# A change to a kernel

A Trainium2 kernel in Tile. Each change is traced through the code before it is run; then its result is given, and at the end why.

## The reference

~~~python
import numpy as np
import jax
import jax.numpy as jnp
def _softmax(x, axis=-1):
    return jax.nn.softmax(x, axis=axis)
def _gelu(x):
    return jax.nn.gelu(x, approximate=True)
def _silu(x):
    return jax.nn.silu(x)
def _sigmoid(x):
    return jax.nn.sigmoid(x)
def _layernorm(x, axis=-1, eps=1e-05):
    m = jnp.mean(x, axis=axis, keepdims=True)
    v = jnp.var(x, axis=axis, keepdims=True)
    return (x - m) / jnp.sqrt(v + eps)
def _scatter_add(tgt, idx, src, axis=0):
    return tgt.at[idx].add(src)
def _segment_sum(src, seg, n):
    return jax.ops.segment_sum(src, seg, n)
kernel_name = 'mk_gnn_ffn_d1_gnn_r8_8e7c6c'
def setup_inputs(seed: int=0):
    np.random.seed(seed)
    _w = jnp.asarray
    def _rec_inputs():
        import jax
        import jax.numpy as jnp
        _gk = jax.random.key(seed)
        x = -0.0002117 + 1 * jax.random.normal(jax.random.fold_in(_gk, 1), (6250, 256), jnp.float32)
        src = jax.random.randint(jax.random.fold_in(_gk, 2), (100000,), 0, 6250, jnp.int32)
        dst = jnp.minimum((6250 * jax.random.uniform(jax.random.fold_in(_gk, 3), (100000,)) ** 2.0).astype(jnp.int32), 49999)
        _o = jnp.argsort(dst, stable=True)
        src = src[_o]
        dst = dst[_o]
        edge_attr_2 = jax.random.uniform(jax.random.fold_in(_gk, 11), (100000, 2), jnp.float32, 0.0, 1)
        return (x, src, dst, edge_attr_2)
    x, src, dst, edge_attr_2 = _rec_inputs()
    def _L0_gnn_setup():
        import jax, jax.numpy as jnp
        import numpy as np
        N_NODES = 12500
        N_EDGES = 200000
        IN_FEATS = 256
        OUT_FEATS = 64
        NUM_HEADS = 4
        key = jax.random.key(seed)
        k_h, k_adj, k_dir, k_wf, k_wr, k_af = jax.random.split(key, 6)
        h = jax.random.normal(k_h, (N_NODES, IN_FEATS), dtype=jnp.float32)
        adj = jax.random.randint(k_adj, (2, N_EDGES), 0, N_NODES, dtype=jnp.int64)
        bit = jax.random.randint(k_dir, (N_EDGES,), 0, 2).astype(jnp.float32)
        direction = jnp.stack([bit, 1.0 - bit], axis=1)
        s_w = float(np.sqrt(6.0 / (IN_FEATS + OUT_FEATS)))
        s_a = float(np.sqrt(6.0 / (NUM_HEADS + OUT_FEATS)))
        W_forward = jax.random.uniform(k_wf, (OUT_FEATS, IN_FEATS), jnp.float32, -s_w, s_w)
        W_reverse = jax.random.uniform(k_wr, (OUT_FEATS, IN_FEATS), jnp.float32, -s_w, s_w)
        attn_forward = jax.random.uniform(k_af, (1, NUM_HEADS, OUT_FEATS), jnp.float32, -s_a, s_a)
        return {'h': h, 'adj': adj, 'direction': direction, 'W_forward': W_forward, 'W_reverse': W_reverse, 'attn_forward': attn_forward}
    _L0_gnn_all = _L0_gnn_setup()
    _L0_gnn_in = {k: v for k, v in _L0_gnn_all.items() if k in ('W_forward', 'W_reverse', 'attn_forward')}
    del _L0_gnn_all
    def _L0_ffn_setup():
        import math
        import jax, jax.numpy as jnp
        import numpy as np
        CAPACITY_FACTOR = 1.25
        key = jax.random.key(seed)
        ks = jax.random.split(key, 5)
        B, L, D, F, E = (8, 1024, 256, 1024, 8)
        h = jax.random.normal(ks[0], (B, L, D), dtype=jnp.float32)
        gate_w = jax.random.normal(ks[1], (D, E), dtype=jnp.float32) * 0.02
        gate_b = jnp.zeros((E,), dtype=jnp.float32)
        w1 = jax.random.normal(ks[2], (E, D, F), dtype=jnp.float32) * (1.0 / math.sqrt(D))
        b1 = jnp.zeros((E, F), dtype=jnp.float32)
        w2 = jax.random.normal(ks[3], (E, F, D), dtype=jnp.float32) * (1.0 / math.sqrt(F))
        b2 = jnp.zeros((E, D), dtype=jnp.float32)
        return {'h': h, 'gate_w': gate_w, 'gate_b': gate_b, 'w1': w1, 'b1': b1, 'w2': w2, 'b2': b2}
    _L0_ffn_all = _L0_ffn_setup()
    _L0_ffn_in = {k: v for k, v in _L0_ffn_all.items() if k in ('gate_w', 'gate_b', 'w1', 'b1', 'w2', 'b2')}
    del _L0_ffn_all
    return {'x': x, 'src': src, 'dst': dst, 'edge_attr_2': edge_attr_2, 'L0_gnn_W_forward': _L0_gnn_in['W_forward'], 'L0_gnn_W_reverse': _L0_gnn_in['W_reverse'], 'L0_gnn_attn_forward': _L0_gnn_in['attn_forward'], 'L0_ffn_gate_w': _L0_ffn_in['gate_w'], 'L0_ffn_gate_b': _L0_ffn_in['gate_b'], 'L0_ffn_w1': _L0_ffn_in['w1'], 'L0_ffn_b1': _L0_ffn_in['b1'], 'L0_ffn_w2': _L0_ffn_in['w2'], 'L0_ffn_b2': _L0_ffn_in['b2']}
def reference(x, src, dst, edge_attr_2, L0_gnn_W_forward, L0_gnn_W_reverse, L0_gnn_attn_forward, L0_ffn_gate_w, L0_ffn_gate_b, L0_ffn_w1, L0_ffn_b1, L0_ffn_w2, L0_ffn_b2):
    import jax
    import jax.numpy as jnp
    def _L0_gnn_ref(h, adj, direction, W_forward, W_reverse, attn_forward):
        import jax, jax.numpy as jnp
        import numpy as np
        N_NODES = 12500
        N_EDGES = 200000
        IN_FEATS = 256
        OUT_FEATS = 64
        NUM_HEADS = 4
        N = h.shape[0]
        H = attn_forward.shape[1]
        h_fwd = h @ W_forward.T
        h_rev = h @ W_reverse.T
        src, dst = (adj[0], adj[1])
        messages = h_fwd[src] * direction[:, 0:1] + h_rev[src] * direction[:, 1:2]
        scores = jnp.einsum('ef,hf->eh', messages, attn_forward[0])
        scores = jax.nn.leaky_relu(scores, negative_slope=0.2)
        exp_scores = jnp.exp(scores - scores.max(axis=0, keepdims=True))
        sum_exp = jax.ops.segment_sum(exp_scores, dst, num_segments=N)
        norm = exp_scores / (sum_exp[dst] + 1e-10)
        outs = [jax.ops.segment_sum(messages * norm[:, hd:hd + 1], dst, num_segments=N) for hd in range(H)]
        out = jnp.stack(outs, axis=1)
        return out.reshape(N, -1)
    def _L0_ffn_ref(h, gate_w, gate_b, w1, b1, w2, b2):
        import math
        import jax, jax.numpy as jnp
        import numpy as np
        CAPACITY_FACTOR = 1.25
        B, L, D = h.shape
        E = gate_w.shape[1]
        T = B * L
        C = max(1, math.ceil(CAPACITY_FACTOR * T / E))
        x = h.reshape(T, D)
        logits = x @ gate_w + gate_b
        probs = jax.nn.softmax(logits, axis=-1)
        idx = jnp.argmax(probs, axis=-1)
        prb = jnp.take_along_axis(probs, idx[:, None], axis=1)[:, 0]
        one_hot = jax.nn.one_hot(idx, E, dtype=jnp.float32)
        pos = (jnp.cumsum(one_hot, axis=0) * one_hot).sum(-1).astype(jnp.int32) - 1
        kept = pos < C
        pos_safe = jnp.where(kept, pos, C)
        buf = jnp.zeros((E, C, D), dtype=h.dtype).at[idx, pos_safe].set(x, mode='drop')
        hmid = jax.nn.relu(jnp.einsum('ecd,edf->ecf', buf, w1) + b1[:, None, :])
        ybuf = jnp.einsum('ecf,efd->ecd', hmid, w2) + b2[:, None, :]
        pos_g = jnp.minimum(pos, C - 1)
        y_tok = ybuf[idx, pos_g] * (prb * kept)[:, None]
        y = y_tok.reshape(B, L, D)
        y = jnp.nan_to_num(y, nan=0.0, posinf=10000.0, neginf=-10000.0)
        return y
    edge_index = jnp.stack([src, dst])
    x = x + _L0_gnn_ref(_layernorm(x, axis=-1), edge_index, edge_attr_2, L0_gnn_W_forward, L0_gnn_W_reverse, L0_gnn_attn_forward)
    x = x + _L0_ffn_ref(_layernorm(x, axis=-1)[None], L0_ffn_gate_w, L0_ffn_gate_b, L0_ffn_w1, L0_ffn_b1, L0_ffn_w2, L0_ffn_b2)[0]
    return x
~~~

## The kernel

This version passes the check below. Parts that the changes do not touch are left out, as marked.

~~~python
from contextlib import ExitStack
import concourse.bass as bass
import concourse.tile as tile
from concourse import mybir
from concourse._compat import with_exitstack
from concourse.masks import make_identity
F32 = mybir.dt.float32
I32 = mybir.dt.int32
AF = mybir.ActivationFunctionType
OP = mybir.AluOpType
AX = mybir.AxisListType
P = 128
# ... lines 13 to 31 left out
):
    nc = tc.nc
    N, D = x.shape
    NE = src.shape[0]
    _, H, O = attn.shape
    E, _, FF = w1.shape
    DC, FC = D // P, FF // P
    EPS = 1e-5
    CAP = max(1, -((-5 * N) // (4 * E)))
    CH = 7
    NT = -(-N // P)
    NCK = NT // CH
# ... lines 44 to 53 left out
    ACC = H * O + H
# ... lines 55 to 57 left out
    NSLOT = E * CAP
    const = ctx.enter_context(tc.tile_pool(name="const", bufs=1))
    wpool = ctx.enter_context(tc.tile_pool(name="wexp", bufs=2))
    dram = ctx.enter_context(tc.tile_pool(name="dram", bufs=1, space=bass.MemoryType.DRAM))
    ident = const.tile([P, P], F32, name="ident")
    make_identity(nc, ident)
    before = const.tile([P, P], F32, name="before")
# ... lines 65 to 75 left out
    zeros = const.tile([P, 1024], F32, name="zeros")
# ... lines 77 to 79 left out
    nc.gpsimd.affine_select(out=big, in_=big, compare_op=OP.is_gt, fill=-1e30, base=P - 1,
                            pattern=[[0, 1]], channel_multiplier=-1)
    node_tab = dram.tile([N, ROW], F32, name="node_tab")
    tabs = [dram.tile([TROWS, ACC], F32, name=f"tab{k}") for k in range(NTAB)]
    buf = dram.tile([NSLOT + NT * P, D], F32, name="buf")
    ybuf = dram.tile([NSLOT + 1, D], F32, name="ybuf")
# ... lines 86 to 92 left out
    def load_nodes(t, c):
        r0 = c * CH * P
# ... lines 95 to 98 left out
        r1 = (NT - 1) * P
        nc.sync.dma_start(t[:, :CH - 1, :], x[r0:r1, :].rearrange("(n p) d -> p n d", p=P))
        nc.sync.dma_start(t[:LAST, CH - 1, :], x[r1:N, :])
    def store_nodes(to, t, c):
        r0 = c * CH * P
# ... lines 104 to 106 left out
        r1 = (NT - 1) * P
# ... lines 108 to 129 left out
    with tc.tile_pool(name="p1", bufs=2) as p1, \
            tc.tile_pool(name="ps1", bufs=2, space=bass.MemoryType.PSUM) as ps1:
# ... lines 132 to 166 left out
    ep = edges.enter_context(tc.tile_pool(name="edges", bufs=1))
# ... lines 168 to 187 left out
    nc.gpsimd.iota(tri, pattern=[[0, 1]], base=TRASH, channel_multiplier=1)
# ... lines 189 to 196 left out
    with tc.tile_pool(name="p2", bufs=4) as p2:
        for g, (j0, j1) in enumerate(groups):
            n = j1 - j0
            gt = p2.tile([P, G, ROW], F32, name="gt")
            for j in range(j0, j1):
                nc.gpsimd.indirect_dma_start(
                    out=gt[:, j - j0, :], out_offset=None, in_=node_tab,
                    in_offset=bass.IndirectOffsetOnAxis(ap=srci[:, j:j + 1], axis=0))
# ... lines 205 to 218 left out
    with tc.tile_pool(name="p3", bufs=2) as p3, \
            tc.tile_pool(name="ps3", bufs=2, space=bass.MemoryType.PSUM) as ps3:
# ... lines 221 to 227 left out
        for g, (j0, j1) in enumerate(groups):
# ... lines 229 to 264 left out
            for i in range(n):
# ... lines 266 to 269 left out
                nc.gpsimd.indirect_dma_start(
                    out=tabs[(j0 + i) % NTAB],
                    out_offset=bass.IndirectOffsetOnAxis(ap=idx[:, i:i + 1], axis=0),
                    in_=r, in_offset=None, compute_op=OP.add)
    edges.close()
    late = ctx.enter_context(tc.tile_pool(name="late", bufs=1))
    x2 = [late.tile([P, CH, D], F32, name=f"x2_{c}") for c in range(NCK)]
# ... lines 277 to 284 left out
    nc.sync.dma_start(gb, bass.AP(tensor=gate_b.tensor, offset=gate_b.offset, ap=[[0, P], [1, E]]))
# ... lines 286 to 289 left out
    base = late.tile([P, E], F32, name="base")
    nc.vector.tensor_scalar(base, rank, -float(CAP), float(CAP * E), op0=OP.mult, op1=OP.add)
    ij = late.tile([P, NT], I32, name="ij")
    nc.gpsimd.iota(ij, pattern=[[P, NT]], base=NSLOT, channel_multiplier=1)
    own = late.tile([P, NT], F32, name="own")
# ... lines 295 to 298 left out
    with tc.tile_pool(name="p4", bufs=2) as p4, \
            tc.tile_pool(name="ps4", bufs=2, space=bass.MemoryType.PSUM) as ps4:
        for c in range(NCK):
            n0, n1 = c * CH, (c + 1) * CH
            r0 = n0 * P
# ... lines 304 to 318 left out
            h = p4.tile([P, CH, D], F32, name="h2", bufs=3)
# ... lines 320 to 342 left out
            prob = p4.tile([P, CH], F32, name="prob")
# ... lines 344 to 360 left out
            has = p4.tile([P, CH], F32, name="has")
# ... lines 362 to 370 left out
            for n in range(CH):
                put = nc.gpsimd.indirect_dma_start(
                    out=buf,
                    out_offset=bass.IndirectOffsetOnAxis(ap=to_put[:, n0 + n:n0 + n + 1], axis=0),
# ... lines 375 to 378 left out
    with tc.tile_pool(name="p5", bufs=2) as p5, \
            tc.tile_pool(name="ps5", bufs=2, space=bass.MemoryType.PSUM) as ps5:
# ... lines 381 to 387 left out
        nc.sync.dma_start(b2b, bass.AP(tensor=b2.tensor, offset=b2.offset, ap=[[0, P], [D, E], [1, D]]))
        half = -(-CAP // 2)
        spans = [(0, half), (half, CAP)]
        rows = [(r, min(r + P, CAP)) for r in range(0, CAP, P)]
        for e in range(E):
# ... lines 393 to 397 left out
            for q in range(0, len(rows), 2):
                pt = ps5.tile([P, DC, 2 * P], F32, name="pt5")
                for i, (a, b) in enumerate(rows[q:q + 2]):
                    xe = p5.tile([P, D], F32, name="xe", bufs=8)
# ... lines 402 to 420 left out
                py = ps5.tile([P, D], F32, name="py")
# ... lines 422 to 431 left out
    with tc.tile_pool(name="p6", bufs=2) as p6:
        for c in range(NCK):
            t = p6.tile([P, CH, D], F32, name="yt")
            for n in range(CH):
                j = c * CH + n
                yg = p6.tile([P, D], F32, name="yg", bufs=4)
                nc.gpsimd.indirect_dma_start(
                    out=yg, out_offset=None, in_=ybuf,
                    in_offset=bass.IndirectOffsetOnAxis(ap=to_get[:, j:j + 1], axis=0))
                nc.scalar.activation(t[:, n, :], yg, AF.Copy, scale=weight[:, j:j + 1])
            fin = p6.tile([P, CH, D], I32, name="fin")
# ... lines 443 to 466 left out
):
    nc = tc.nc
    N, D = x.shape
    NE = src.shape[0]
    _, H, O = attn.shape
    E, _, FF = w1.shape
    DC, FC = D // P, FF // P
    EPS = 1e-5
    CAP = max(1, -((-5 * N) // (4 * E)))
    CH = 7
    NT = -(-N // P)
    NCK = NT // CH
# ... lines 479 to 482 left out
    ACC = H * O + H
    ET = -(-NE // P)
    EFULL = NE // P
    EREST = NE - EFULL * P
    EB = -(-ET // P)
    GB = 12
    def tiles_of(n, sign):
        u = (n / N) ** 0.5
# ... lines 491 to 500 left out
    TROWS = N + P - 1
    PASS = (256, 256, 256, 256)
    NP = len(PASS)
    SM = max(PASS)
    OFF = [sum(PASS[:p]) for p in range(NP + 1)]
    TOT = OFF[NP]
    NSLOT = E * TOT
    CK = 4
    chunks = [list(range(t, min(t + CK, NT))) for t in range(1, NT, CK)] + [[0]]
# ... lines 510 to 512 left out
    flags = ctx.enter_context(tc.tile_pool(name="flags", bufs=1))
    bad_i = flags.tile([1, 1], I32, name="bad_i")
    dram = ctx.enter_context(tc.tile_pool(name="dram", bufs=1, space=bass.MemoryType.DRAM))
    node_tab = dram.tile([N, ROW], F32, name="node_tab")
# ... lines 517 to 523 stand in the diff
    wpool = fast.enter_context(tc.tile_pool(name="wexp", bufs=2))
    ident = const.tile([P, P], F32, name="ident")
    make_identity(nc, ident)
    upto = const.tile([P, P], F32, name="upto")
    nc.gpsimd.memset(upto, 1.0)
    nc.gpsimd.affine_select(out=upto, in_=upto, compare_op=OP.is_ge, fill=0.0, base=0,
                            pattern=[[1, P]], channel_multiplier=-1)
    first_row = const.tile([P, P], F32, name="first_row")
    nc.gpsimd.memset(first_row, 1.0)
    nc.gpsimd.affine_select(out=first_row, in_=first_row, compare_op=OP.is_ge, fill=0.0, base=0,
                            pattern=[[0, P]], channel_multiplier=-1)
# ... lines 535 to 538 left out
    zeros = const.tile([P, 1024], F32, name="zeros")
    nc.vector.memset(zeros, 0.0)
    no_edge = const.tile([P, 1], F32, name="no_edge")
    nc.gpsimd.memset(no_edge, 0.0)
    nc.gpsimd.affine_select(out=no_edge, in_=no_edge, compare_op=OP.is_ge, fill=-1e30,
                            base=EREST - 1, pattern=[[0, 1]], channel_multiplier=-1)
    iq = const.tile([P, P], I32, name="iq")
    nc.gpsimd.iota(iq, pattern=[[1, P]], base=0, channel_multiplier=0)
    lane = const.tile([P, P], F32, name="lane")
    nc.vector.tensor_copy(lane, iq)
    def load_nodes(t, tiles):
        n, r0 = len(tiles), tiles[0] * P
        if tiles[-1] < NT - 1:
            nc.sync.dma_start(t, x[r0:r0 + n * P, :].rearrange("(n p) d -> p n d", p=P))
            return
        nc.vector.memset(t[96:P, n - 1, :], 0.0)
        r1 = (NT - 1) * P
        nc.sync.dma_start(t[:, :n - 1, :], x[r0:r1, :].rearrange("(n p) d -> p n d", p=P))
        nc.sync.dma_start(t[:LAST, n - 1, :], x[r1:N, :])
    def store_nodes(to, t, tiles):
        n, r0 = len(tiles), tiles[0] * P
# ... lines 560 to 562 left out
        r1 = (NT - 1) * P
# ... lines 564 to 588 left out
    with tc.tile_pool(name="p1", bufs=2) as p1, \
            tc.tile_pool(name="ps1", bufs=2, space=bass.MemoryType.PSUM) as ps1:
# ... lines 591 to 607 left out
        for c in range(NCK):
            xt = p1.tile([P, CH, D], F32, name="xt", bufs=3)
            tiles = list(range(c * CH, (c + 1) * CH))
# ... lines 611 to 623 left out
    ep = edges.enter_context(tc.tile_pool(name="edges", bufs=1))
# ... lines 625 to 635 left out
    with tc.tile_pool(name="pi", bufs=1) as pi, \
            tc.tile_pool(name="psi", bufs=2, space=bass.MemoryType.PSUM) as psi:
# ... lines 638 to 668 left out
    with tc.tile_pool(name="psf", bufs=1, space=bass.MemoryType.PSUM) as psf:
# ... lines 670 to 686 left out
    for tile_, g0, g1 in lasts:
        nc.vector.tensor_tensor(carry_from[:, g0:g1], tile_, high[:, g0:g1], OP.is_equal)
    base_f = pp.tile([1, NG], F32, name="base_f")
    nc.vector.tensor_scalar(base_f, begin[0:1, :], 0.0, float(N - 1), op0=OP.max, op1=OP.min)
    nc.vector.tensor_copy(base_i, base_f)
    t0 = pp.tile([P, ET], F32, name="t0")
    nc.vector.tensor_scalar(t0[:, 0:HEAD], local[:, 0:HEAD], float(P - 1), None, op0=OP.subtract)
# ... lines 694 to 699 left out
    nc.vector.tensor_scalar(wrong[:, 2:3], wrong[:, 2:3], float(WROWS), None, op0=OP.is_gt)
# ... lines 701 to 705 left out
    nc.vector.tensor_scalar(wrong[0:1, 4:5], wrong[0:1, 4:5], 0.0, None, op0=OP.is_le)
    nc.vector.tensor_scalar(wrong[:, 5:6], starts[:, 0:1], float(P - 1), None, op0=OP.is_gt)
    ready = []
    nr = 0
    for tiles in chunks[:-1]:
        top = min((tiles[-1] + 1) * P, N)
        g = next((g for g, (i0, i1) in enumerate(groups) if i0 >= tiles_of(top, 1)), NG)
        if g < NG:
            nc.vector.tensor_scalar(t0[:, nr:nr + 1], starts[:, g:g + 1], float(top), None, op0=OP.is_lt)
            nr += 1
# ... lines 716 to 723 stand in the diff
    order = [(i, min(i + GB, TOP)) for i in range(HEAD, TOP, GB)]
    if TOP < ET:
        order.append((TOP, ET))
# ... lines 727 to 735 left out
    nc.scalar.dma_start(gb, bass.AP(tensor=gate_b.tensor, offset=gate_b.offset, ap=[[0, P], [1, E]]))
    b2b = ep.tile([P, E, D], F32, name="b2b")
    nc.scalar.dma_start(b2b, bass.AP(tensor=b2.tensor, offset=b2.offset, ap=[[0, P], [D, E], [1, D]]))
    b1t = ep.tile([P, E * FC], F32, name="b1t")
    with tc.tile_pool(name="pb1", bufs=1) as pb1, \
            tc.tile_pool(name="psb", bufs=1, space=bass.MemoryType.PSUM) as psb:
        b1n = pb1.tile([E * FC, P], F32, name="b1n")
# ... lines 743 to 746 left out
        ii = pb1.tile([P, NT], I32, name="ii")
        nc.gpsimd.iota(ii[:, :E], pattern=[[-1, E]], base=E, channel_multiplier=0)
        rank = ep.tile([P, E], F32, name="rank")
# ... lines 750 to 755 stand in the diff
        nc.vector.tensor_scalar(valid, own, float(NSLOT + N), None, op0=OP.is_lt)
    base = ep.tile([P, E], F32, name="base")
    nc.vector.tensor_scalar(base, rank, -float(TOT), float(TOT * E), op0=OP.mult, op1=OP.add)
    carry = ep.tile([P, E], F32, name="carry")
    nc.vector.memset(carry, 0.0)
# ... lines 761 to 766 stand in the diff
    place = ep.tile([P, NT], F32, name="place")
    prob = ep.tile([P, NT], F32, name="prob")
    slot = ep.tile([P, NT], F32, name="slot")
    weight = ep.tile([P, NT], F32, name="weight")
    to_get = ep.tile([P, NT], I32, name="to_get")
    to_put = ep.tile([P, NT], I32, name="to_put")
    tinies = ep.tile([P, len(chunks), H], F32, name="tinies")
# ... lines 774 to 783 stand in the diff
        def turn(b, k0, k1):
            o = P + H + b % 2 * (2 + H) * GB
            return fixed[:, o + k0 * GB:o + k1 * GB]
# ... lines 787 to 791 left out
        def term(to, nb, got):
            top = p4.tile([P, H], F32, name="top_s")
# ... lines 794 to 796 left out
            over = p4.tile([P, H], F32, name="over_s", bufs=2)
            nc.vector.tensor_reduce(over, pm, AX.X, OP.max)
            nc.vector.tensor_sub(over, over, shift)
            nc.vector.tensor_scalar(to, over, SPREAD, None, op0=OP.min)
            nc.scalar.activation(to, to, AF.Exp)
            yield 0.0
            nc.vector.tensor_scalar(to, to, 1e-10, None, op0=OP.mult)
            got.append(over)
        gts, vs = {}, {}
        pool_work = []
        def gathers(b):
            i0, i1 = order[b]
            gts[b] = p2.tile([P, GB, ROW], F32, name="gt", bufs=3)
            for i in range(i0, i1):
                nc.gpsimd.indirect_dma_start(
                    out=gts[b][:, i - i0, :], out_offset=None, in_=node_tab,
                    in_offset=bass.IndirectOffsetOnAxis(ap=srci[:, i:i + 1], axis=0))
                if (i - i0) % 2 == 1 and pool_work:
                    pool_work.pop(0)()
# ... lines 816 to 860 left out
        taken = {"released": 0, "passes": 0, "before": None, "pv": None}
        def windows(b, half):
# ... lines 863 to 874 left out
            if a0 == g0:
                taken["pv"] = ps2.tile([P, ACC], F32, name="pv", bufs=2)
            pv = taken["pv"]
            for i in range(a0, a1):
                if g and i == g1 - 1:
                    nc.tensor.matmul(pv[0:1, :], carry_from[:, g - 1:g], taken["before"], start=False, stop=False)
# ... lines 881 to 883 left out
            r = p2.tile([P, ACC], F32, name="r", bufs=3)
            nc.scalar.copy(r, pv)
            if g is None:
                nc.sync.dma_start(sums_b, r)
                return
            row = nc.values_load(base_i[0:1, g:g + 1], engines=(mybir.EngineType.SP,), min_val=0,
                                 max_val=N - 1, skip_runtime_bounds_check_because="clamped")
            nr = P if g == NG - 1 else WROWS
            nc.sync.dma_start(sums[bass.ds(row, nr), :], r[:nr, :])
            taken["before"] = vl if a1 == i1 else v[:, a1 - 1 - i0, :]
        def wide(a, k):
            return a.unsqueeze(2).to_broadcast([P, k, E])
        def every(a, k):
            return a.unsqueeze(1).to_broadcast([P, k, E])
        def route(c, p):
# ... lines 899 to 905 stand in the diff
            if n0 == 0:
                part_b = p4.tile([P, 1, ACC], F32, name="part_b")
                nc.sync.dma_start(part_b, sums_b[0:P, :].rearrange("(n p) a -> p n a", p=P))
# ... lines 909 to 913 left out
            den = p4.tile([P, CK, H], F32, name="den")[:, :k, :]
            nc.vector.tensor_scalar(den, part[:, :, H * O:ACC], 0.0, 3e38, op0=OP.is_equal, op1=OP.mult)
# ... lines 916 to 919 left out
            attn_out = part[:, :, 0:H * O].rearrange("p n (h o) -> p n h o", h=H)
            nc.vector.tensor_mul(attn_out, attn_out, den.unsqueeze(3).to_broadcast([P, k, H, O]))
            nc.vector.tensor_add(x2, x2, part[:, :, 0:H * O])
# ... lines 923 to 929 stand in the diff
                kk = min(2, k - n)
                pt = ps2.tile([P, 2, DC, P], F32, name="pt", tag="acc", bufs=3)
                for q in range(kk):
                    for d in range(DC):
                        nc.tensor.transpose(pt[:, q, d, :], h[:, n + q, d * P:(d + 1) * P], ident)
                ht = p4.tile([P, 2, DC, P], F32, name="ht", bufs=2)
                nc.scalar.copy(ht[:, :kk], pt[:, :kk])
                hts.append(ht)
            yield 0.43 * k
            pl = ps2.tile([P, CK, E], F32, name="pl", tag="acc", bufs=3)
# ... lines 940 to 944 left out
            lg = p4.tile([P, CK, E], F32, name="lg")[:, :k, :]
            nc.vector.tensor_add(lg, pl[:, :k, :], every(gb, k))
            top = p4.tile([P, CK], F32, name="top")[:, :k]
            nc.vector.tensor_reduce(top, lg, AX.X, OP.max)
            hot = hots[:, n0:n1, :]
            nc.vector.tensor_tensor(hot, lg, wide(top, k), OP.is_equal)
            nc.vector.tensor_mul(hot, hot, every(rank, k))
            first = p4.tile([P, CK], F32, name="first")[:, :k]
            nc.vector.tensor_reduce(first, hot, AX.X, OP.max)
            nc.vector.tensor_tensor(hot, hot, wide(first, k), OP.is_equal)
            if n1 == NT:
                nc.vector.tensor_mul(hot, hot, wide(valid[:, n0:n1], k))
            nc.vector.tensor_sub(lg, lg, wide(top, k))
            ex = p4.tile([P, CK, E], F32, name="ex")[:, :k, :]
            nc.scalar.activation(ex, lg, AF.Exp)
            pre = ps2.tile([P, 2, CK, E], F32, name="pre", tag="acc", bufs=3)
# ... lines 961 to 963 left out
            cum = p4.tile([P, CK, E], F32, name="cum")[:, :k, :]
            if n0 == 0:
                nc.vector.tensor_scalar(carry, carry, float(CAP), None, op0=OP.min)
                nc.vector.tensor_copy(head_n, pre[:, 1, 0, :])
# ... lines 968 to 970 left out
            nc.vector.tensor_add(cum, cum, pre[:, 0, :k])
            nc.vector.tensor_mul(cum, cum, hot)
# ... lines 973 to 978 stand in the diff
            has = p4.tile([P, CK], F32, name="has")[:, :k]
            if n0 == 0:
                nc.vector.tensor_copy(has, valid[:, n0:n1])
            else:
                nc.vector.scalar_tensor_tensor(has, place[:, n0:n1], float(CAP), valid[:, n0:n1],
                                               op0=OP.is_le, op1=OP.mult)
            tmp = p4.tile([P, CK], F32, name="tmp")[:, :k]
            nc.vector.tensor_sub(tmp, slot[:, n0:n1], own[:, n0:n1])
            nc.vector.tensor_mul(tmp, tmp, has)
            nc.vector.tensor_add(tmp, tmp, own[:, n0:n1])
            nc.vector.tensor_scalar(to_put[:, n0:n1], tmp, 0.0, float(NSLOT + NT * P - 1),
                                    op0=OP.max, op1=OP.min)
            def put(n):
# ... lines 992 to 998 stand in the diff
                    tc.declare_no_dep(ins.ins, other.ins, reason="rows of an earlier pass")
                puts.append(ins)
            todo.extend(lambda n=n: put(n) for n in range(k))
        def begin_pass(p):
            nc.vector.tensor_sub(lead, base, done)
            nc.vector.tensor_scalar(lead, lead, float(OFF[p] - 1), None, op0=OP.add)
        def end_pass(p):
            nc.vector.tensor_scalar(kept, carry, float(CAP), None, op0=OP.min)
            if p == NP - 1:
                nc.vector.tensor_copy(kept, carry)
            nc.vector.tensor_sub(late_by[:, p, :], kept, done)
            nc.vector.tensor_scalar(late_by[:, p, :], late_by[:, p, :], float(OFF[p]), float(OFF[min(p + 2, NP)]),
# ... lines 1011 to 1018 stand in the diff
                nc.sync.dma_start(w1s[i], w1[jobs[i][1]].rearrange("(c p) f -> p c f", p=P))
        def fetch_w2(i):
            if i < len(jobs):
                w2s[i] = wpool.tile([P, FC, D], F32, name="w2t")
                nc.sync.dma_start(w2s[i], w2[jobs[i][1]].rearrange("(c p) d -> p c d", p=P))
        def fetch_rows(i):
            if i < len(jobs) and i not in xs and jobs[i][0] < taken["released"]:
                p, e = jobs[i]
                S = PASS[p]
# ... lines 1028 to 1034 stand in the diff
            xT = p5.tile([P, DC, SM], F32, name="xT", bufs=1)
            for j0 in range(0, S // P, 2):
                k = min(2, S // P - j0)
                px = ps2.tile([P, DC, 2 * P], F32, name="px")[:, :, :k * P]
                for j in range(k):
                    for d in range(DC):
                        nc.tensor.transpose(px[:, d, j * P:(j + 1) * P], xe[:, j0 + j, d * P:(d + 1) * P], ident)
                nc.scalar.copy(xT[:, :, j0 * P:(j0 + k) * P], px)
                yield xT
        behind = []
        def outputs(py, i, j0, k):
            p, e = jobs[i]
            S = PASS[p]
            J = S // P
            a = e * TOT + OFF[p]
            y = p5.tile([P, 2, D], F32, name="y")[:, :k, :]
            nc.vector.tensor_add(y, py, b2b[:, e, :].unsqueeze(1).to_broadcast([P, k, D]))
# ... lines 1052 to 1060 stand in the diff
            cost = next(ffn, None)
            for job in late:
                outputs(*job)
            return cost
        def experts():
# ... lines 1066 to 1069 left out
            for i, (p, e) in enumerate(jobs):
                S = PASS[p]
                J = S // P
                FB = 512 // S
                while taken["released"] <= p:
# ... lines 1075 to 1079 left out
                w1t, w2t = w1s.pop(i), w2s.pop(i)
                hf = p5.tile([P, FC, SM], F32, name="hf", bufs=1)
                for f0 in range(0, FC, FB):
                    ph = ps2.tile([P, FB, S], F32, name="ph", tag="acc", bufs=3)
                    for f in range(f0, f0 + FB):
                        for d in range(DC):
                            nc.tensor.matmul(ph[:, f - f0, :], w1t[:, d, f * P:(f + 1) * P], xT[:, d, :S],
                                             start=(d == 0), stop=(d == DC - 1))
                    for f in range(f0, f0 + FB):
                        nc.scalar.activation(hf[:, f, :S], ph[:, f - f0, :], AF.Relu,
                                             bias=b1t[:, e * FC + f:e * FC + f + 1])
                    yield 0.85 * FB * J
# ... lines 1092 to 1095 left out
                for j0 in range(0, J, 2):
# ... lines 1097 to 1100 left out
                    py = ps2.tile([P, 2, D], F32, name="py", tag="acc", bufs=3)[:, :k, :]
# ... lines 1102 to 1107 left out
                    behind.append((py, i, j0, k))
                    yield 3.4
                fetch_w2(i + 2)
        def settle(n0, n1):
            k = n1 - n0
            has = p4.tile([P, NT], F32, name="has_l")[:, :k]
            if n0 > EARLY:
                t = p4.tile([P, NT, E], F32, name="cnt_l")[:, :k, :]
                nc.vector.tensor_mul(t, hots[:, n0:n1, :], every(head_n, k))
                nc.vector.tensor_reduce(has, t, AX.X, OP.add)
                nc.vector.tensor_add(has, has, place[:, n0:n1])
                nc.vector.scalar_tensor_tensor(has, has, float(CAP), valid[:, n0:n1], op0=OP.is_le, op1=OP.mult)
            else:
                nc.vector.tensor_copy(has, valid[:, n0:n1])
            nc.vector.tensor_mul(weight[:, n0:n1], prob[:, n0:n1], has)
            nc.vector.scalar_tensor_tensor(has, slot[:, n0:n1], -float(NSLOT), has, op0=OP.add, op1=OP.mult)
            nc.vector.tensor_scalar(has, has, 0.0, -float(NSLOT), op0=OP.min, op1=OP.max)
            nc.vector.tensor_scalar(to_get[:, n0:n1], has, float(NSLOT), None, op0=OP.add)
        fetched = []
        def fetch_outputs(tiles):
            k, n0 = len(tiles), tiles[0]
            yg = p6.tile([P, 2, D], F32, name="yg", bufs=3)[:, :k, :]
            for n in range(k):
                nc.gpsimd.indirect_dma_start(
                    out=yg[:, n, :], out_offset=None, in_=ybuf,
                    in_offset=bass.IndirectOffsetOnAxis(ap=to_get[:, n0 + n:n0 + n + 1], axis=0))
            xr = p6.tile([P, 2, D], F32, name="xr")[:, :k, :]
            nc.sync.dma_start(xr, x2_d[n0 * P:(n0 + k) * P, :].rearrange("(n p) d -> p n d", p=P))
            fetched.append((tiles, yg, xr))
        def finish():
            tiles, yg, xr = fetched.pop(0)
# ... lines 1139 to 1149 stand in the diff
        routing, todo = [], []
        ffn = experts()
        held = []
# ... lines 1153 to 1156 left out
        def routes_of(c):
# ... lines 1158 to 1160 left out
            if chunks[c][-1] == LASTS[next_p]:
                end_pass(next_p)
                wait_pass.append(next_p)
                next_p += 1
                if next_p < NP:
                    begin_pass(next_p)
                yield 0.0
        def step_routing(k):
            nonlocal credit
            for _ in range(k):
                while routing:
                    cost = next(routing[0], None)
                    if cost is None:
                        routing.pop(0)
# ... lines 1175 to 1177 left out
        def step_experts(share):
            nonlocal credit
            credit = min(credit + share, share)
            while credit > 0 and b > 12:
                cost = step_ffn()
                if cost is None:
# ... lines 1184 to 1187 left out
        started = {}
        for b in range(NB + 1):
            for p in [p for p, at in started.items() if b >= at]:
# ... lines 1191 to 1198 stand in the diff
            if b:
                windows(b - 1, 0)
            step_experts(SHARE / 2)
# ... lines 1202 to 1207 left out
            while next_c < len(chunks) and done_at[next_c] < b:
                routing.append(routes_of(next_c))
# ... lines 1210 to 1214 left out
            if b + 3 < NB:
                gathers(b + 3)
            if not pool_work and not held and not todo:
# ... lines 1218 to 1223 stand in the diff
                step_ffn()
        for put in pool_work + held + todo:
            put()
        taken["released"] = NP
        last = [0] + [t for t in LASTS[:-1]] + [NT - 1]
        fetch = []
        for q in range(NP):
            tiles = list(range(last[q] + 1, last[q + 1] + 1))
            fetch.append([tiles[i:i + 2] for i in range(0, len(tiles), 2)])
        fetch[-1].append([0])
# ... lines 1234 to 1258 stand in the diff
            pass
        over = got[0]
        near = p4.tile([P, len(chunks), H], F32, name="near")
        nc.vector.tensor_sub(near, tiny.unsqueeze(1).to_broadcast([P, len(chunks), H]), tinies)
        nc.vector.scalar_tensor_tensor(near, least, 2.0 ** -20, near, op0=OP.mult, op1=OP.subtract)
        bad = p4.tile([P, 5], F32, name="bad")
        nc.vector.tensor_reduce(bad[:, 0:1], near.rearrange("p c h -> p (c h)"), AX.X, OP.min)
        nc.vector.tensor_scalar(bad[:, 0:1], bad[:, 0:1], 0.0, 0.0, op0=OP.is_ge, op1=OP.is_equal)
        nc.vector.tensor_reduce(bad[:, 1:2], over, AX.X, OP.max)
        nc.vector.tensor_scalar(bad[:, 1:2], bad[:, 1:2], SPREAD, 0.0, op0=OP.is_le, op1=OP.is_equal)
        nc.vector.tensor_reduce(bad[:, 2:3], wrong, AX.X, OP.max)
        nc.vector.tensor_reduce(bad[:, 3:4], late_by[:, 0:NP, :].rearrange("p k e -> p (k e)"), AX.X, OP.max)
        nc.vector.tensor_reduce(bad[:, 4:5], bad[:, 0:4], AX.X, OP.max)
# ... lines 1272 to 1277 stand in the diff
                           skip_runtime_bounds_check_because="a count over 128 partitions")
    with tc.If(bad_v > 0):
        general_path(tc, x, src, dst, edge_attr, w_fwd, w_rev, attn, gate_w, gate_b, w1, b1, w2, b2, out)
# ... lines 1281 to 1283 left out
def kernel(**inputs):
# ... lines 1285 to 1291 left out
    for name in _INS:
        a = _np.ascontiguousarray(inputs[name])
        arrays[f"in_{name}_dram"] = a
        args.append(nc.dram_tensor(f"in_{name}_dram", a.shape, _mybir.dt.from_np(a.dtype), kind="ExternalInput").ap())
    for i, (shape, dtype) in enumerate(_OUTS):
        dt = _mybir.dt.from_np(_np.dtype(dtype))
        args.append(nc.dram_tensor(f"out_{i}_dram", shape, dt, kind="ExternalOutput").ap())
# ... lines 1299 to 1303 left out
~~~

## The check

Each version is built for the chip and then run in the instruction-level simulator with its race detector on. The run must end, and the outputs must be finite and agree with the reference within bounds. A version can fail by a data race, a semaphore race, a deadlock, NaN or inf, wrong values, a read of memory that it has not written, or a refusal by the build. The simulator fills memory that was never written with NaN and refuses most reads of bytes that still belong to an earlier tile. Tile gives a tile its slot at its first write; tiles of one tag take their slots in the order in which the code first writes them, while other ready work may be reordered; a deadlock over slots is found when the kernel is built. The race detector takes semaphore waits and drains, with what follows from them, as order. Queue order serves between TensorE's matmuls and transposes, except in the row-tile case below; on another engine it does not order a compute instruction's write after an earlier compute instruction's read, whatever the distance. It also counts as data races, when nothing orders them, two engines on one PSUM bank and 32-partition quadrant, reads included; two matmuls from different row tiles of one tiling mode into one bank and quadrant; and two Pool instructions in which different Q7 cores both read or both write the same 16 partitions, the cores being counted from each operand's start partition. A wait on an engine's compute instruction covers its earlier compute instructions. Most reads of SBUF or PSUM bytes last written under another tensor's name are refused, padding included.

## Change 1, to the kernel above

~~~diff
--- before.py
+++ after.py
@@ -517,7 +517,8 @@
     sums = dram.tile([TROWS, ACC], F32, name="sums")
     sums_b = dram.tile([P, ACC], F32, name="sums_b")
     x2_d = dram.tile([NT * P, D], F32, name="x2_d")
-    buf = dram.tile([NSLOT + NT * P, D], F32, name="buf")
+    BW = 2 * D + 2
+    buf = dram.tile([NSLOT + NT * P, BW], F32, name="buf")
     ybuf = dram.tile([NSLOT + 1, D], F32, name="ybuf")
     fast = ctx.enter_context(ExitStack())
     const = fast.enter_context(tc.tile_pool(name="const", bufs=1))
@@ -716,8 +717,15 @@
         ready.append(g)
     nc.vector.tensor_reduce(wrong[:, 6:7], t0[:, 0:nr], AX.X, OP.max)
     prep.close()
-    def clear(t, r):
-        nc.sync.dma_start(t[r:r + 512, :].rearrange("(p n) d -> p (n d)", n=4), zeros)
+    def clear(r):
+        nc.sync.dma_start(buf[r:r + 512, 0:D].rearrange("(p n) d -> p n d", n=4),
+                          zeros.rearrange("p (n d) -> p n d", n=4))
+    def clear_last(e):
+        r0, r1 = e * TOT + OFF[NP - 1], (e + 1) * TOT
+        J = PASS[NP - 1] // P
+        nc.sync.dma_start(ybuf[r0:r1, :].rearrange("(p n) d -> p (n d)", n=J), zeros[:, 0:J * D])
+        nc.sync.dma_start(buf[r0:r1, 2 * D:BW].rearrange("(p n) k -> p n k", n=J),
+                          zeros[:, 0:2 * J].rearrange("p (n k) -> p n k", k=2))
     nc.sync.dma_start(sums[N:TROWS, :], zeros[0:TROWS - N, 0:ACC])
     nc.sync.dma_start(sums[0:P, :], zeros[:, 0:ACC])
     nc.sync.dma_start(ybuf[NSLOT:NSLOT + 1, :], zeros[0:1, :D])
@@ -750,6 +758,10 @@
         nc.vector.tensor_copy(rank, ii[:, :E])
         ij = pb1.tile([P, NT], I32, name="ij")
         nc.gpsimd.iota(ij, pattern=[[P, NT]], base=NSLOT, channel_multiplier=1)
+        il = pb1.tile([P, PASS[NP - 1] // P], I32, name="il")
+        nc.gpsimd.iota(il, pattern=[[1, PASS[NP - 1] // P]], base=1, channel_multiplier=PASS[NP - 1] // P)
+        nth = ep.tile([P, PASS[NP - 1] // P], F32, name="nth")
+        nc.vector.tensor_copy(nth, il)
         own = ep.tile([P, NT], F32, name="own")
         nc.vector.tensor_copy(own, ij)
         valid = ep.tile([P, NT], F32, name="valid")
@@ -761,6 +773,7 @@
     kept = ep.tile([P, E], F32, name="kept")
     done = ep.tile([P, E], F32, name="done")
     nc.vector.memset(done, 0.0)
+    room = ep.tile([P, E], F32, name="room")
     lead = ep.tile([P, E], F32, name="lead")
     head_n = ep.tile([P, E], F32, name="head_n")
     hots = ep.tile([P, NT, E], F32, name="hots")
@@ -774,10 +787,11 @@
     least = ep.tile([P, len(chunks), H], F32, name="least")
     late_by = ep.tile([P, 2 * NP + 1, E], F32, name="late_by")
     puts, x_loads = [], []
-    with tc.tile_pool(name="p2", bufs=2) as p2, tc.tile_pool(name="p4", bufs=1) as p4, \
-            tc.tile_pool(name="p5", bufs=2) as p5, tc.tile_pool(name="p6", bufs=2) as p6, \
+    with tc.tile_pool(name="p4", bufs=1) as p4, tc.tile_pool(name="p5", bufs=2) as p5, \
             tc.tile_pool(name="ps2", bufs=1, space=bass.MemoryType.PSUM) as ps2, \
-            tc.manual_schedule():
+            tc.manual_schedule(), ExitStack() as last_pools:
+        edge_pools = ExitStack()
+        p2 = edge_pools.enter_context(tc.tile_pool(name="p2", bufs=2))
         fixed = ps2.tile([P, P + H + 2 * (2 + H) * GB], F32, name="fixed")
         nc.vector.tensor_copy(fixed[:, 0:P], lane)
         lane_p, shift_p = fixed[:, 0:P], fixed[:, P:P + H]
@@ -899,7 +913,9 @@
             tiles = chunks[c]
             k, n0 = len(tiles), tiles[0]
             n1, r0 = n0 + k, n0 * P
-            x2 = p4.tile([P, CK, D], F32, name="x2")[:, :k, :]
+            hx = p4.tile([P, CK, BW], F32, name="hx", bufs=2)[:, :k, :]
+            h, x2 = hx[:, :, 0:D], hx[:, :, D:2 * D]
+            nc.vector.tensor_scalar(hx[:, :, 2 * D], own[:, n0:n1], float(1 - NSLOT), None, op0=OP.add)
             load_nodes(x2, tiles)
             part = p4.tile([P, CK, ACC], F32, name="part")[:, :k, :]
             nc.sync.dma_start(part, sums[r0:r0 + k * P, :].rearrange("(n p) a -> p n a", p=P))
@@ -923,7 +939,6 @@
             nc.sync.dma_start(x2_d[r0:r0 + k * P, :].rearrange("(n p) d -> p n d", p=P), x2)
             mv, sd = moments(p4, x2, k)
             yield 0.0
-            h = p4.tile([P, CK, D], F32, name="h2", bufs=2)[:, :k, :]
             normalized(p4, h, x2, mv, sd, k)
             hts = []
             for n in range(0, k, 2):
@@ -973,6 +988,7 @@
             nc.vector.tensor_reduce(place[:, n0:n1], cum, AX.X, OP.add)
             nc.vector.tensor_reduce(prob[:, n0:n1], ex, AX.X, OP.add)
             nc.vector.reciprocal(prob[:, n0:n1], prob[:, n0:n1])
+            nc.vector.tensor_copy(hx[:, :, 2 * D + 1], prob[:, n0:n1])
             nc.vector.tensor_mul(ex, hot, every(lead, k))
             nc.vector.tensor_reduce(slot[:, n0:n1], ex, AX.X, OP.add)
             nc.vector.tensor_add(slot[:, n0:n1], slot[:, n0:n1], place[:, n0:n1])
@@ -992,7 +1008,7 @@
                 ins = nc.gpsimd.indirect_dma_start(
                     out=buf,
                     out_offset=bass.IndirectOffsetOnAxis(ap=to_put[:, n0 + n:n0 + n + 1], axis=0),
-                    in_=h[:, n, :], in_offset=None)
+                    in_=hx[:, n, :], in_offset=None)
                 for other in puts:
                     tc.declare_no_dep(ins.ins, other.ins, reason="each token has a row of its own")
                 for other in x_loads:
@@ -1011,8 +1027,10 @@
                                     op0=OP.add, op1=OP.is_gt)
             nc.vector.tensor_scalar(done, done, float(PASS[p]), None, op0=OP.add)
             nc.vector.tensor_tensor(done, done, kept, OP.min)
+            if p == NP - 2:
+                nc.vector.tensor_scalar(room, done, -1.0, float(CAP), op0=OP.mult, op1=OP.add)
         jobs = [(p, e) for p in range(NP) for e in range(E)]
-        w1s, w2s, xs = {}, {}, {}
+        w1s, w2s, xs, xm = {}, {}, {}, {}
         def fetch_w1(i):
             if i < len(jobs):
                 w1s[i] = wpool.tile([P, DC, FF], F32, name="w1t")
@@ -1028,7 +1046,10 @@
                 J = S // P
                 a = e * TOT + OFF[p]
                 xs[i] = p5.tile([P, SM // P, D], F32, name="xe", bufs=3)[:, :J, :]
-                x_loads.append(nc.sync.dma_start(xs[i], buf[a:a + S, :].rearrange("(p j) d -> p j d", j=J)))
+                x_loads.append(nc.sync.dma_start(xs[i], buf[a:a + S, 0:D].rearrange("(p j) d -> p j d", j=J)))
+                if p == NP - 1:
+                    xm[i] = p6.tile([P, J, D + 2], F32, name="xm", bufs=E)
+                    x_loads.append(nc.sync.dma_start(xm[i], buf[a:a + S, D:BW].rearrange("(p j) d -> p j d", j=J)))
         def columns(i):
             S = PASS[jobs[i][0]]
             xe = xs.pop(i)
@@ -1052,9 +1073,35 @@
             up = p5.tile([P, 2, D], F32, name="up", bufs=1)[:, :k, :]
             nc.vector.tensor_scalar(up, y, 0.0, None, op0=OP.max)
             nc.vector.scalar_tensor_tensor(y, y, 0.0, up, op0=OP.min, op1=OP.add)
-            nc.sync.dma_start(ybuf[a:a + S, :].rearrange("(p j) d -> p j d", j=J)[:, j0:j0 + k, :], y)
+            if p < NP - 1:
+                nc.sync.dma_start(ybuf[a:a + S, :].rearrange("(p j) d -> p j d", j=J)[:, j0:j0 + k, :], y)
+            else:
+                scatters.append((last_outputs(y, xm[i], e), xm[i]))
             if e == E - 1 and j0 + k == J:
                 taken["passes"] = p + 1
+        scatters = []
+        def last_outputs(y, xe, e):
+            J = PASS[NP - 1] // P
+            number, pr = xe[:, :, D], xe[:, :, D + 1]
+            w = p6.tile([P, J], F32, name="w_l")
+            nc.vector.tensor_scalar(w, nth, room[:, e:e + 1], None, op0=OP.is_le)
+            nc.vector.scalar_tensor_tensor(w, number, float(P), w, op0=OP.is_le, op1=OP.max)
+            nc.vector.tensor_mul(w, w, pr)
+            to = p6.tile([P, J], F32, name="to_f")
+            nc.vector.tensor_scalar(to, number, 0.0, float(2 * N), op0=OP.is_equal, op1=OP.mult)
+            row = p6.tile([P, J], I32, name="row_l", bufs=E)
+            nc.vector.scalar_tensor_tensor(row, number, -1.0, to, op0=OP.add, op1=OP.add)
+            for j in range(J):
+                nc.scalar.activation(y[:, j, :], y[:, j, :], AF.Copy, scale=w[:, j:j + 1])
+            nc.vector.tensor_add(xe[:, :, 0:D], xe[:, :, 0:D], bounded(y, J))
+            return row
+        def bounded(y, k):
+            fin = p6.tile([P, 2, D], I32, name="fin")[:, :k, :]
+            nc.vector.tensor_scalar(fin, y, 0.0, 0.0, op0=OP.mult, op1=OP.is_equal)
+            o = p6.tile([P, 2, D], F32, name="o")[:, :k, :]
+            nc.vector.tensor_scalar(o, y, 1e4, -1e4, op0=OP.min, op1=OP.max)
+            nc.vector.copy_predicated(o, fin, y)
+            return o
         def step_ffn():
             late = behind[:]
             del behind[:]
@@ -1139,11 +1186,7 @@
             k, n0 = len(tiles), tiles[0]
             for n in range(k):
                 nc.scalar.activation(yg[:, n, :], yg[:, n, :], AF.Copy, scale=weight[:, n0 + n:n0 + n + 1])
-            fin = p6.tile([P, 2, D], I32, name="fin", bufs=1)[:, :k, :]
-            nc.vector.tensor_scalar(fin, yg, 0.0, 0.0, op0=OP.mult, op1=OP.is_equal)
-            o = p6.tile([P, 2, D], F32, name="o", bufs=1)[:, :k, :]
-            nc.vector.tensor_scalar(o, yg, 1e4, -1e4, op0=OP.min, op1=OP.max)
-            nc.vector.copy_predicated(o, fin, yg)
+            o = bounded(yg, k)
             nc.vector.tensor_add(o, o, xr)
             store_nodes(out, o, tiles)
         SHARE = 10.0
@@ -1191,8 +1234,9 @@
                 taken["released"] = p + 1
                 del started[p]
             if b < NSLOT // 512:
-                clear(buf, 512 * b)
-                clear(ybuf, 512 * b)
+                clear(512 * b)
+            if b < E:
+                clear_last(b)
             if b < NB:
                 messages(b)
             step_routing(1)
@@ -1218,6 +1262,8 @@
                 for p in wait_pass:
                     started[p] = b + 3
                 del wait_pass[:]
+        edge_pools.close()
+        p6 = last_pools.enter_context(tc.tile_pool(name="p6", bufs=2))
         while routing:
             step_routing(1)
             for _ in range(2):
@@ -1234,25 +1280,7 @@
         settle(1, EARLY + 1)
         settle(EARLY + 1, NT)
         settle(0, 1)
-        work, pieces, counted = [], 0, 0
-        while step_ffn() is not None or behind:
-            while counted < taken["passes"] - 1:
-                work += fetch[counted]
-                counted += 1
-            pieces += 1
-            if pieces % 3 == 0:
-                if len(fetched) > 1 or fetched and not work:
-                    finish()
-                if work:
-                    fetch_outputs(work.pop(0))
-        for q in range(counted, NP - 1):
-            work += fetch[q]
-        for tiles in work + fetch[NP - 1]:
-            if len(fetched) > 1:
-                finish()
-            fetch_outputs(tiles)
-        while fetched:
-            finish()
+        nc.vector.tensor_sub(room, room, head_n)
         tiny = p4.tile([P, H], F32, name="tiny_all")
         got = []
         for _ in term(tiny, NB, got):
@@ -1272,6 +1300,39 @@
         pb_ = ps2.tile([P, 1], F32, name="pb_", tag="acc", bufs=3)
         nc.tensor.matmul(pb_, ones, bad[:, 4:5], start=True, stop=True)
         nc.vector.tensor_copy(bad_i, pb_[0:1, :])
+        def write_last():
+            rows, xe = scatters.pop(0)
+            for j in range(PASS[NP - 1] // P):
+                ins = nc.gpsimd.indirect_dma_start(
+                    out=out, out_offset=bass.IndirectOffsetOnAxis(ap=rows[:, j:j + 1], axis=0),
+                    in_=xe[:, j, 0:D], in_offset=None, bounds_check=N - 1, oob_is_err=False)
+                for other in written:
+                    tc.declare_no_dep(ins.ins, other.ins, reason="each token has a row of its own")
+                written.append(ins)
+        work, written, pieces, counted = [], [], 0, 0
+        while step_ffn() is not None or behind:
+            while counted < min(taken["passes"] - 1, NP - 2):
+                work += fetch[counted]
+                counted += 1
+            if taken["passes"] == NP - 1 and counted == NP - 2:
+                work += fetch[NP - 2] + fetch[NP - 1]
+                counted = NP
+            pieces += 1
+            if pieces % 2 == 0:
+                if len(fetched) > 1 or fetched and not work:
+                    finish()
+                if work:
+                    fetch_outputs(work.pop(0))
+            if counted == NP and not work and not fetched:
+                while scatters:
+                    write_last()
+        while work or fetched:
+            if len(fetched) > 1 or not work:
+                finish()
+            if work:
+                fetch_outputs(work.pop(0))
+        while scatters:
+            write_last()
     edges.close()
     fast.close()
     bad_v = nc.values_load(bad_i[0:1, 0:1], min_val=0, max_val=P,
~~~

### Trace

1. The hunks, in order.
 - `buf` grows to `BW = 2*D+2 = 514` columns: normalized row, residual row, token number, probability.
 - `clear(r)` zeroes only `buf[r:r+512, 0:D]`. `clear_last(e)` zeroes the last pass's rows of `ybuf` and columns `2*D:BW` of `buf`.
 - New `il`, `nth` and `room`. Pool `p2` moves into `edge_pools`; `p6` opens later in `last_pools`.
 - `hx` (p4, bufs=2) replaces `x2` and `h2`; column 512 takes the number, 513 the probability.
 - Puts send whole `hx` rows. `end_pass(NP-2)` sets `room`.
 - `fetch_rows` adds `xm` for the last pass. `outputs` sends that pass to `last_outputs`. `bounded` is factored out.
 - `clear_last(b)` runs for `b < E`. The tail loop moves after the `bad` computation, and `write_last` scatters to `out`.

2. Shapes of the clears. P=128, D=256, N=6250, E=8, TOT=1024, NSLOT=8192. `clear(512*b)` runs for b=0..15; the source `zeros` viewed as [128,4,256] matches a destination of [128,4,256]. `clear_last` has J=2. Its ybuf piece is [128,512] from `zeros[:,0:512]`, and its buf piece is [128,2,2] from `zeros[:,0:4]`. For e=0 the rows are 768..1023, for e=7 7936..8191. All are legal.

3. Does every early ybuf row have a writer before a gather, now that the full clear is gone? `fetch[0]` enters `work` at `passes` = 2, `fetch[1]` at 3, so slots of pass q and q+1 have been stored. `fetch[2]+fetch[3]` enter at `passes == 3`, with pass 3 rows zeroed by `clear_last`. `late_by` flags a token later than the next pass. The index NSLOT row is written by `ybuf[NSLOT:NSLOT+1]`. This closes for ordinary data.

4. Are the `hx` rows fully written before a put? Columns 0:256 by `normalized`, 256:512 by `load_nodes` and the update, 512 by the `tensor_scalar` on `own`, 513 by the copy of `prob`. For tile 48, LAST = 6250-6144 = 106; the memset of partitions 96..127 precedes the load. A whole put row is therefore defined.

5. The token number: `own = NSLOT + 128n + p`, so column 512 holds index+1, from 1 upward; 0 marks an empty slot. Floats below 2^24 are exact. In `last_outputs`, an empty slot gives `to = 12500` and `row = 12499`, above `N-1 = 6249`, so `bounds_check` with `oob_is_err=False` drops it. A live slot gives its index.

6. The capacity test. The old rule was `place + head_n <= CAP`. In the last pass `place = done + nth`, so the condition is `nth <= CAP - done - head_n`. `room` is `CAP - done` at `end_pass(2)` and loses `head_n` after `settle`. `number <= P` keeps tile 0, as `settle(0,1)` does with `valid`. `il` is base 1, multiplier 2, step 1, so `nth = 2p+j+1`, which agrees with the `(p j)` view. The arithmetic matches.

7. Which bytes does `xm` read, and who wrote them? `xm[i]` loads `buf[a:a+S, D:BW]`, columns 256..513 of all 256 rows of each expert's last pass. Columns 512..513 come from `clear_last` or a put. Columns 256..511 come only from a put: `clear` covers `0:D`, `clear_last` covers `2*D:BW`, and no printed line clears `D:2*D`.

8. Are there last-pass rows with no put? The slots number 8*1024 = 8192 and the tokens 6250, so at least 1942 slots stay empty. CAP is ceil(7812.5/8) = 977, below 1024. Expert loads near 781 on average leave a pass starting at offset 768 mostly empty. So `xm`'s DMA does read DRAM that nothing wrote, on every schedule.

9. Could the value be harmless? `tensor_add(xe[:, :, 0:D], xe[:, :, 0:D], bounded(y, J))` then adds to NaN in those rows. `write_last` drops them by row 12499, so no NaN reaches `out`. The weight w = 0 there touches only `y`, not the residual columns. Final values would be right, but the check counts a read of unwritten memory, and NaN on the way is what that read delivers. The first access is the `xm` load; the add comes after it.

10. Order of the scatters. `store_nodes(out, ...)` and `write_last` both write `out`. A scatter is issued only once `work` and `fetched` are empty, and `declare_no_dep` is given only between scatters, whose live rows are distinct. Dependencies on the earlier stores stay in force. Zero-valued ybuf rows make those stores finite before overwriting.

11. Puts and loads. The no-dep between puts and `x_loads` covers earlier passes; the last pass is released by `taken["released"] = NP` after all `todo` puts. The xm load keeps its dependency on puts.

12. Slots and space. `hx` takes 2*8224 bytes in place of 12288, and `xm` takes 8*2080 = 16640 bytes (2064 padded to a multiple of 32) in p6, which no longer coexists with p2. The total cannot be formed from the printed lines. `hx` is first written at the start of `route`, earlier than `h2` was, and needs the puts of chunk c-2. `gathers` pops six per full batch and a chunk has four, so draining is plausible; lines 1202 to 1207 and 1210 to 1214 are left out.

13. Operands. `copy_predicated` with an I32 mask and `activation` with a [P,1] scale repeat existing forms. `room[:, e:e+1]` is a per-partition scalar. `p6` is named in closures before it opens, yet the last-pass jobs run after it.

14. Weighing: the certain suspect is the never-written residual columns of empty last-pass rows, read by the `xm` load before anything else can go wrong. The slot question of step 12 is only possible. The forecast is a refusal as a read of unwritten memory.

Verdict before the run: it reads memory that it has not written, or goes out of bounds (chance of passing: 40 in 100).

### Result

The version produced NaN or inf.

~~~text
NonfiniteError: buf_65 has 25600 nan elements, 38.759689922480625%
~~~

## Trying a fix

Steps 7 and 8 found this. The 66048 elements behind 38.76% are one `xm` tile, 128 * 2 * 258, and 25600 NaN are 100 empty rows of columns `D:2 * D`. `clear_last` has to zero `D:BW`, all that the `xm` load reads.

~~~diff
--- before.py
+++ after.py
@@ -725,6 +725,6 @@
         J = PASS[NP - 1] // P
         nc.sync.dma_start(ybuf[r0:r1, :].rearrange("(p n) d -> p (n d)", n=J), zeros[:, 0:J * D])
-        nc.sync.dma_start(buf[r0:r1, 2 * D:BW].rearrange("(p n) k -> p n k", n=J),
-                          zeros[:, 0:2 * J].rearrange("p (n k) -> p n k", k=2))
+        nc.sync.dma_start(buf[r0:r1, D:BW].rearrange("(p n) k -> p n k", n=J),
+                          zeros[:, 0:(BW - D) * J].rearrange("p (n k) -> p n k", k=BW - D))
     nc.sync.dma_start(sums[N:TROWS, :], zeros[0:TROWS - N, 0:ACC])
     nc.sync.dma_start(sums[0:P, :], zeros[:, 0:ACC])
~~~

The eight calls now zero columns 256 to 513 of every last-pass row, and `clear` already covers 0 to 255, so empty rows reach `xm` finite. The source takes 516 of the 1024 columns of `zeros`; no tile or DMA is added. The clears stay ahead of the puts in the code, as before. The remaining risk is a fault hidden so far in the scatters to `out` or in `last_outputs`, both reached only after the `xm` load. Chance of passing: 80 in 100.

The patched version passed the check.

The run confirms that nothing in the simulator objects any longer; the patched version was not run on a chip. The patch cures the fault and adds no wait. It gives up only the narrow clear: eight DMAs now write 258 columns per row instead of 2. Widening `clear(r)` would also serve, but it covers more rows, and its source view of `zeros` already uses all 1024 columns. The forecast's "The clears stay ahead of the puts in the code" guesses at left-out lines.

## Why change 1 failed

The rule comes from the check: memory never written holds NaN. A load therefore needs a writer for each byte that it covers, rows without a token included. Before the change `buf` had rows of `D` columns, and `clear(buf, 512 * b)` zeroed them whole.

On a chip, not run, the code shows no harm. An empty slot has number 0, so its row is 12499, which `bounds_check=N - 1` drops. The stale residual touches only that dropped row, so only the checker objects.

The trace in hindsight. Steps 7 to 9 decided it.

Step 8's "mostly empty" is false for the reported load: 100 of its 256 rows were empty and 156 filled. Its inference from an average load of 781 fails as well: `end_pass` sets `done` to the smaller of `done + PASS[p]` and `kept`, and `begin_pass` places the next token at `OFF[p]`, so an earlier pass may close before it is full and offset 768 need not hold an expert's 769th token. Step 14's "refusal as a read of unwritten memory" is false in form: the run reported `NonfiniteError`, the NaN on the way that step 9 names.

The other numbers recount: 1942 empty slots, 12499, 16640 and 2 × 8224 bytes.

The first result settles step 12's space doubt and a slot deadlock at build, because a program was run. Step 12's draining argument rested on left-out lines. The failing run left open the order of `write_last` after the stores and the arithmetic of step 6; the patched version passed with both as they stood.

To carry over. When a DRAM row is widened and rows without a token are still loaded, whole or in part, check column range by column range that a clear or a put writes every byte the load covers, even if those rows are dropped later.
